# A change to a kernel

A Trainium2 kernel in Tile. Each change is traced through the code before it is run; then its result is given, and at the end why.

## The inputs

From the reference program:

~~~python
kernel_name = 'mk_rec_standalone_d1_rec_eca47e'
def setup_inputs(seed: int = 0):
    np.random.seed(seed)
    _w = jnp.asarray
    def _rec_inputs():
        import jax
        import jax.numpy as jnp
        _rk = jax.random.key(seed)
        r_x = -0.000520686 + 1.00062 * jax.random.normal(jax.random.fold_in(_rk, 1), (4096, 32, 16), jnp.float32)
        return r_x
    r_x = _rec_inputs()
    def _L0_rec_setup():
        import jax, jax.numpy as jnp
        import numpy as np
        EPS = 1e-05
        ROWS, FIELDS, EMB = (4096, 32, 16)
        def _batchnorm(h, gamma, beta):
            mean = jnp.mean(h, axis=(0, 2), keepdims=True)
            var = jnp.var(h, axis=(0, 2), keepdims=True)
            return (h - mean) * jax.lax.rsqrt(var + EPS) * gamma[None, :, None] + beta[None, :, None]
        def _cin_layer(out, x, W, b, gamma, beta):
            r, _, e = x.shape
            h = jnp.einsum('rne,rfe->rnfe', out, x).reshape(r, -1, e)
            h = jnp.einsum('rce,oc->roe', h, W) + b[None, :, None]
            return _batchnorm(h, gamma, beta)
        key = jax.random.key(seed)
        k = jax.random.split(key, 5)
        x = jax.random.normal(k[0], (ROWS, FIELDS, EMB), dtype=jnp.float32)
        W1 = jax.random.normal(k[1], (128, 1024), dtype=jnp.float32) * (1.0 / np.sqrt(1024))
        b1 = jax.random.normal(k[2], (128,), dtype=jnp.float32) * 0.01
        W2 = jax.random.normal(k[3], (128, 2048), dtype=jnp.float32) * (1.0 / np.sqrt(2048))
        b2 = jax.random.normal(k[4], (128,), dtype=jnp.float32) * 0.01
        g1 = jnp.ones((128,), jnp.float32)
        beta1 = jnp.zeros((128,), jnp.float32)
        g2 = jnp.ones((128,), jnp.float32)
        beta2 = jnp.zeros((128,), jnp.float32)
        return {'x': x, 'W1': W1, 'b1': b1, 'g1': g1, 'beta1': beta1, 'W2': W2, 'b2': b2, 'g2': g2, 'beta2': beta2}
    _L0_rec_all = _L0_rec_setup()
    _L0_rec_in = {k: v for k, v in _L0_rec_all.items() if k in ('W1', 'b1', 'g1', 'beta1', 'W2', 'b2', 'g2', 'beta2', )}
    del _L0_rec_all
    return {
        "r_x": r_x,
        "L0_rec_W1": _L0_rec_in["W1"],
        "L0_rec_b1": _L0_rec_in["b1"],
        "L0_rec_g1": _L0_rec_in["g1"],
        "L0_rec_beta1": _L0_rec_in["beta1"],
        "L0_rec_W2": _L0_rec_in["W2"],
        "L0_rec_b2": _L0_rec_in["b2"],
        "L0_rec_g2": _L0_rec_in["g2"],
        "L0_rec_beta2": _L0_rec_in["beta2"],
    }
~~~

## The kernel

This version passes the check below.

~~~python
from contextlib import ExitStack, nullcontext
import concourse.bass as bass
import concourse.tile as tile
from concourse import mybir
from concourse._compat import with_exitstack
FP = mybir.dt.float32
AF = mybir.ActivationFunctionType
ALU = mybir.AluOpType
AX = mybir.AxisListType
P = 128
ROWS, FIELDS, EMB = 4096, 32, 16
SITES = ROWS * EMB
HALF = SITES // 2
T = 512
NC = HALF // T
NT = 2 * NC
RT = T // EMB
KEEP = 64
EPS = 1e-5
WRAP = 48
GROUP = 8
SG = 20
LAST = 4
STAGES = (3, 0, 1, 2)
DIFF = 16
BEGIN = 6
ENDING = 4
@with_exitstack
def tile_cin(ctx: ExitStack, tc: tile.TileContext, xa, xb, xr, w1, w1m, w2, bn, out):
    nc = tc.nc
    const = ctx.enter_context(tc.tile_pool(name="const", bufs=1))
    dram = ctx.enter_context(tc.tile_pool(name="dram", bufs=1, space=bass.MemoryType.DRAM))
    sums = ctx.enter_context(tc.tile_pool(name="sums", bufs=1))
    spool = ctx.enter_context(tc.tile_pool(name="spool", bufs=2))
    epool = ctx.enter_context(tc.tile_pool(name="epool", bufs=2))
    xpool = ctx.enter_context(tc.tile_pool(name="xpool", bufs=1))
    bpool = ctx.enter_context(tc.tile_pool(name="bpool", bufs=2))
    apool = ctx.enter_context(tc.tile_pool(name="apool", bufs=6))
    psum = ctx.enter_context(tc.tile_pool(name="psum", bufs=6, space=bass.MemoryType.PSUM))
    factors = ctx.enter_context(tc.tile_pool(name="factors", bufs=2, space=bass.MemoryType.PSUM))
    low, high = slice(0, KEEP), slice(KEEP, P)
    def load_bn():
        bn_sb = const.tile([P, 6], FP, tag="bn", name="bn_sb")
        nc.scalar.dma_start(bn_sb, bn)
        return bn_sb
    eps = const.tile([P, 1], FP, tag="eps", name="eps")
    nc.vector.memset(eps, EPS)
    nc.scalar.activation(const.tile([P, 1], FP, tag="sd", name="table"), eps, AF.Sqrt)
    class Stats:
        def __init__(self, name, tiles, more):
            self.name = name
            full, rest = divmod(tiles - LAST, SG)
            self.sizes = [SG] * full + [rest] * (rest > 0) + [LAST]
            n = len(self.sizes)
            self.groups = const.tile([P, n + more, 3], FP, tag=f"groups{name}", name=f"groups{name}")
            self.more = self.groups[:, n:]
            for g, size in enumerate(self.sizes):
                nc.vector.memset(self.groups[:, g, 0:1], float(size * T))
            self.group = self.at = 0
        def add(self, h):
            if self.at == 0:
                self.stats = spool.tile([P, SG, 6], FP, tag=f"stats{self.name}", name=f"stats{self.name}")
            nc.vector.bn_stats(self.stats[:, self.at, :], h)
            self.at += 1
            if self.at == self.sizes[self.group]:
                group = self.groups[:, self.group]
                nc.vector.bn_aggr(group[:, 1:3], self.stats[:, : self.at].rearrange("p a b -> p (a b)"))
                nc.vector.tensor_scalar(group[:, 2:3], group[:, 2:3], float(self.at * T), None, ALU.mult)
                self.at = 0
                self.group += 1
    class ScaleShift:
        def __init__(self, ss, rows, groups, gamma, beta, factor=1.0):
            self.groups = groups.rearrange("p a b -> p (a b)")[rows]
            self.gamma, self.beta, self.factor, self.ss = gamma[rows], beta[rows], factor, ss[rows]
            mv = const.tile([P, 2], FP, tag="mv", name="mv")
            columns = (const.tile([P, 1], FP, tag=tag, name=tag) for tag in ("sd", "ve", "mean", "r", "c", "rg"))
            self.mv = mv[rows]
            self.sd, self.half_ve, self.mean, self.r, self.c, self.rg = (column[rows] for column in columns)
            self.eps = eps[rows]
        def moments(self):
            return nc.vector.bn_aggr(self.mv, self.groups)
        def root(self):
            return nc.scalar.activation(self.sd, self.mv[:, 1:2], AF.Sqrt, bias=self.eps)
        def negatives(self):
            nc.vector.tensor_scalar(self.half_ve, self.mv[:, 1:2], EPS, -0.5, ALU.add, ALU.mult)
            return nc.vector.tensor_scalar(self.mean, self.mv[:, 0:1], -self.factor, None, ALU.mult)
        def inverse(self):
            nc.vector.reciprocal(self.r, self.sd)
            return nc.vector.tensor_scalar(self.c, self.r, self.r, self.half_ve, ALU.mult, ALU.mult)
        def scaled(self):
            return nc.scalar.activation(self.rg, self.r, AF.Identity, scale=self.gamma)
        def results(self):
            nc.vector.tensor_scalar(self.ss[:, 0:1], self.c, 1.5, self.rg, ALU.add, ALU.mult)
            return nc.vector.tensor_scalar(self.ss[:, 1:2], self.mean, self.ss[:, 0:1], self.beta, ALU.mult, ALU.add)
        def all(self):
            for step in (self.moments, self.root, self.negatives, self.inverse, self.scaled, self.results):
                step()
    def load_a(c, i):
        a = apool.tile([P, 2 * T], FP, tag="a", name="a")
        nc.sync.dma_start(a, hs[c][16 * i : 16 * (i + 1), :].unsqueeze(1).to_broadcast([16, 8, 2 * T]))
        return a
    def load_b(c):
        b = bpool.tile([P, 4, T], FP, tag="b", name="b")
        at = xb.offset + 2 * c * WRAP * T
        nc.sync.dma_start(b, bass.AP(xb.tensor, at, [[0, 16], [4 * T, 8], [1, 4 * T]]))
        return b
    def load_bx(c):
        bx = bpool.tile([P, 4, T], FP, tag="bx", name="bx")
        at = xb.offset + ((2 * c + 1) * WRAP + 2) * T
        nc.sync.dma_start(bx[:, 2:4], bass.AP(xb.tensor, at, [[0, 16], [4 * T, 8], [1, 2 * T]]))
        d = diffs[c // DIFF][c % DIFF * 8 : (c % DIFF + 1) * 8, :]
        to = bx[:, 0:2].rearrange("p q t -> p (q t)")
        nc.sync.dma_start(to, d.unsqueeze(0).to_broadcast([16, 8, 2 * T]))
        return bx
    xs = xpool.tile([P, 2, 2 * T], FP, tag="x", name="xs")
    xd = xpool.tile([P, 2 * T], FP, tag="xd", name="xd")
    def load_x(g, k):
        at = xb.offset + ((2 * DIFF * g + 1) * WRAP + 2 * k) * T
        nc.sync.dma_start(xs[:, k], bass.AP(xb.tensor, at, [[2 * WRAP * T, DIFF], [4 * T, 8], [1, 2 * T]]))
    def negate(part):
        x = xs[:, 0, part * T : (part + 1) * T]
        return nc.scalar.activation(x, x, AF.Identity, scale=-1.0)
    def difference(part):
        to = slice(part * T // 2, (part + 1) * T // 2)
        return nc.vector.tensor_reduce(xd[:, to], xs[:, :, to].rearrange("p k t -> p t k"), AX.X, ALU.add)
    def store_difference(g):
        return nc.scalar.dma_start(diffs[g], xd)
    EARLY = [(12, lambda: load_x(0, 1)), (16, lambda: load_x(0, 0)), (41, lambda: store_difference(0))]
    EARLY += [(30 + 2 * k, lambda k=k: negate(k)) for k in range(2)]
    EARLY += [(34 + 2 * k, lambda k=k: difference(k)) for k in range(4)]
    EARLY += [(72, lambda: load_b(0)), (80, lambda: load_bx(0))]
    EARLY += [(88 + 8 * k, lambda i=i: load_a(0, i)) for k, i in enumerate(STAGES)]
    early = []
    loads = []
    def loaded(c):
        if c == 0:
            b, bx, *a = early[-6:]
        else:
            with tc.issue_after(loads[-1].ins):
                b, bx = load_b(c), load_bx(c)
                a = [load_a(c, i) for i in STAGES]
        return dict(zip(STAGES, a)), b, bx
    lasts = {}
    def queue(engine, make):
        with tc.issue_after(lasts[engine].ins) if engine in lasts else nullcontext():
            lasts[engine] = make()
        return lasts[engine]
    ones = epool.tile([P, T], FP, tag="ed", name="ones")
    nc.vector.memset(ones, 1.0)
    begun = factors.tile([P, T], FP, tag="f", name="begun")
    for _ in range(BEGIN):
        nc.tensor.matmul(begun, ones[:, :P], ones, start=True, stop=True)
    select = bpool.tile([KEEP, 4, 16, 8], FP, tag="b", name="select")
    nc.gpsimd.memset(select, 1.0)
    nc.gpsimd.affine_select(
        out=select,
        in_=select,
        pattern=[[-16, 4], [-1, 16], [0, 8]],
        compare_op=ALU.is_equal,
        fill=0.0,
        base=0,
        channel_multiplier=1,
    )
    spread = const.tile([KEEP, P], FP, tag="spread", name="spread")
    block = const.tile([KEEP, 4], FP, tag="block", name="block")
    hs = [dram.tile([KEEP, 2 * T], FP, tag=f"h{c}", name=f"h{c}") for c in range(NC)]
    diffs = [dram.tile([P, 2 * T], FP, tag=f"x{g}", name=f"x{g}") for g in range(NC // DIFF)]
    d1 = sums.tile([P, ROWS // 2], FP, tag="sum", name="d1")
    stats1 = Stats(1, NT - ENDING, 2 * ENDING)
    ss1 = const.tile([P, 2], FP, tag="ss1", name="ss1")
    with ExitStack() as one:
        lpool = one.enter_context(tc.tile_pool(name="lpool", bufs=4))
        rpool = one.enter_context(tc.tile_pool(name="rpool", bufs=1))
        opool = one.enter_context(tc.tile_pool(name="opool", bufs=2))
        kpool = one.enter_context(tc.tile_pool(name="kpool", bufs=3))
        zpool = one.enter_context(tc.tile_pool(name="zpool", bufs=4))
        wpool = one.enter_context(tc.tile_pool(name="wpool", bufs=1))
        def load_rem(g):
            r = rpool.tile([P, 2 * T], FP, tag="r", name="r")
            with tc.issue_after(loads[-1].ins) if loads else nullcontext():
                nc.sync.dma_start(r, bass.AP(xr.tensor, xr.offset + g * P * 2 * T, [[2 * T, P], [1, 2 * T]]))
            return r
        def load_main(t):
            a = lpool.tile([P, 2 * T], FP, tag="a", name="a")
            nc.sync.dma_start(
                a, bass.AP(xa.tensor, xa.offset + t * FIELDS * 2 * T, [[2 * T, FIELDS], [0, 4], [1, 2 * T]])
            )
            b = lpool.tile([P, 2 * T], FP, tag="b", name="b")
            at_b = bass.AP(xb.tensor, xb.offset + (t * WRAP + 2) * T, [[T, FIELDS], [4 * T, 4], [1, 2 * T]])
            loads.append(nc.sync.dma_start(b, at_b))
            return a, b
        w1_sb = wpool.tile([P, 6, P], FP, tag="w1", name="w1_sb")
        nc.scalar.dma_start(w1_sb, w1)
        w1m_sb = zpool.tile([P, 6, P], FP, tag="z", name="w1m_sb")
        nc.scalar.dma_start(w1m_sb, w1m)
        bn_sb = load_bn()
        w2_sb = const.tile([P, 16, P], FP, tag="w2", name="w2_sb")
        s_sb = const.tile([P, 4, 4, 2, KEEP], FP, tag="s", name="s_sb")
        neg_sb = const.tile([P, 2, 2, KEEP], FP, tag="neg", name="neg_sb")
        b1, g1, beta1, b2, g2, beta2 = (bn_sb[:, k : k + 1] for k in range(6))
        nc.gpsimd.tensor_tensor(w1_sb, w1_sb, w1m_sb, ALU.add)
        def combine_weights():
            w = w2_sb.rearrange("p (i j) o -> p i j o", j=4)
            a11, a21, a12, a22 = (w[:, :, j : j + 2, m] for j in (0, 2) for m in (low, high))
            s1, s2, s3, s4 = (s_sb[:, k] for k in range(4))
            minus = []
            for q in range(2):
                minus.append((neg_sb[:, q, 0], a21[:, STAGES[0], q], a11[:, STAGES[0], q], ALU.subtract))
                nc.vector.tensor_scalar(neg_sb[:, q, 1], a21[:, STAGES[0], q], -1.0, None, ALU.mult)
            for to, x, y, op in (
                (s1, a21, a22, ALU.add),
                (s2, s1, a11, ALU.subtract),
                (s3, a11, a21, ALU.subtract),
                (s4, a12, s2, ALU.subtract),
                *minus,
            ):
                nc.vector.tensor_tensor(to, x, y, op)
        pss = {}
        eds = {}
        late_evictions = []
        kept = {}
        def finish(t):
            c, half = divmod(t, 2)
            ps = pss.pop(t)
            to = slice(half * KEEP, (half + 1) * KEEP)
            if half == 0:
                eds[c] = epool.tile([P, T], FP, tag="ed", name="ed")
                kept[c] = kpool.tile([KEEP, 2 * T], FP, tag="h", name="kept")
            ed = eds[c]
            e = opool.tile([P, T], FP, tag="e", name="e")
            nc.scalar.activation(e, ps, AF.Identity, bias=b1)
            stats1.add(e)
            h = kept[c]
            nc.scalar.activation(h[:, half * T : (half + 1) * T], ps[:KEEP, :], AF.Identity, bias=b1[:KEEP])
            if half == 1:
                nc.scalar.dma_start(hs[c], kept.pop(c))
            done = nc.scalar.activation(ed[to, :], ps[KEEP:, :], AF.Identity, bias=b1[KEEP:])
            if half == 1:
                sum_direct(c)
            return done
        def sum_direct(c):
            return nc.vector.tensor_reduce(
                d1[:, c * RT : (c + 1) * RT],
                eds.pop(c).rearrange("p (r e) -> p r e", e=EMB),
                AX.X,
                ALU.add,
            )
        def leftovers(r):
            zr = rpool.tile([P, T], FP, tag="zr", name="zr")
            nc.vector.tensor_tensor(zr, r[:, :T], r[:, T:], ALU.mult)
            return zr
        def add_leftovers(t, zr):
            for k in range(4):
                rows = slice(32 * k, 32 * (k + 1))
                ended = t == k == 0
                nc.tensor.matmul(
                    pss[t + k], w1_sb[rows, 4 + t % GROUP // 4, :], zr[rows, :], start=not ended, stop=ended
                )
        def multiply_main(z, a, b, k):
            n = k.stop - k.start
            return nc.vector.tensor_tensor(
                z[:, k],
                a.rearrange("p (a t) -> p a t", a=2)[:, k].unsqueeze(2).to_broadcast([P, n, 2, T]),
                b.rearrange("p (b t) -> p b t", b=2).unsqueeze(1).to_broadcast([P, n, 2, T]),
                ALU.mult,
            )
        ending = NT - ENDING
        main = [load_main(0)]
        r = load_rem(0)
        for t in range(NT - ENDING):
            s = t % GROUP
            if s == 4 and t + 4 < NT:
                r = load_rem(t // GROUP + 1)
            if t + 1 < NT:
                main.append(load_main(t + 1))
            if s == 0 and t > 0:
                zr = leftovers(r)
            z = zpool.tile([P, 2, 2, T], FP, tag="z", name="z")
            for k in (slice(0, 1), slice(1, 2)) if t == 0 else (slice(0, 2),):
                product = multiply_main(z, *main[0], k)
            main.pop(0)
            if t == 0:
                with tc.issue_after(product.ins):
                    zr = leftovers(r)
            if s % 4 == 0:
                for k in range(4):
                    pss[t + k] = psum.tile([P, T], FP, tag="ps", name="ps")
            if s % 4 == 0 and t > 0:
                add_leftovers(t, zr)
            for m in range(4):
                nc.tensor.matmul(
                    pss[t], w1_sb[:, m, :], z[:, m // 2, m % 2, :], start=(t == m == 0), stop=(t > 0 and m == 3)
                )
            if t == 0:
                add_leftovers(t, zr)
            if t > 0 and t < ending - 1:
                evicted = finish(t - 1)
            if t == 20:
                combine_weights()
                b1_swapped = const.tile([P, 1], FP, tag="b1s", name="b1_swapped")
                for x, y in ((low, high), (high, low)):
                    nc.vector.tensor_copy(b1_swapped[x], b1[y])
            if t == 0:
                continue
            with tc.issue_after(loads[-1].ins), tc.issue_after(product.ins), tc.issue_after(evicted.ins):
                if t == 12:
                    nc.vector.tensor_reduce(spread, select.rearrange("k i n f -> k (n f) i"), AX.X, ALU.max)
                if t == 14:
                    nc.vector.tensor_reduce(block, select.rearrange("k i n f -> k i (n f)"), AX.X, ALU.max)
                if t == 6:
                    nc.sync.dma_start(w2_sb, w2)
                for at, load in EARLY:
                    if t == at:
                        early.append(load())
        half_of = (low, high)
        def matmul(ps, w, z, start, stop):
            queue("pe", lambda: nc.tensor.matmul(ps, w, z, start=start, stop=stop))
        def add_halves(banks, zs, direct, ks, begun, ended):
            for m in range(4):
                for k in ks:
                    matmul(
                        banks[k][half_of[(k + direct) % 2]],
                        w1_sb[:, m, half_of[direct]],
                        zs[k][:, m // 2, m % 2, :],
                        m == 0 and not begun,
                        m == 3 and ended,
                    )
        def add_leftovers_halves(banks, zr, direct, begun):
            for k in range(ENDING):
                rows = slice(32 * k, 32 * (k + 1))
                to = banks[k][half_of[(k + direct) % 2]]
                matmul(to, w1_sb[rows, 5, half_of[direct]], zr[rows, :], k not in begun, k in begun)
        zs = []
        for k in range(ENDING):
            if k + 1 < ENDING:
                main.append(load_main(ending + k + 1))
            zs.append(zpool.tile([P, 2, 2, T], FP, tag="z", name="z"))
            queue("dve", lambda: multiply_main(zs[k], *main.pop(0), slice(0, 2)))
        with tc.issue_after(lasts["dve"].ins):
            for t in (ending - 2, ending - 1):
                evicted = finish(t)
        banks = [psum.tile([P, T], FP, tag="ps", name="ps") for _ in range(ENDING)]
        add_leftovers_halves(banks, zr, 0, ())
        for c in range(NC - ENDING // 2, NC):
            ks = tuple(2 * c + half - ending for half in range(2))
            add_halves(banks, zs, 0, ks, True, True)
            h = kpool.tile([KEEP, 2 * T], FP, tag="h", name="kept")
            for half, k in enumerate(ks):
                at = half_of[half]
                to = h[:, half * T : (half + 1) * T]
                bias = (b1, b1_swapped)[half][at]
                with tc.issue_after(evicted.ins):
                    queue("act", lambda: nc.scalar.activation(to, banks[k][at], AF.Identity, bias=bias))
                stats = stats1.more[low, 2 * k : 2 * k + 2].rearrange("p a b -> p (a b)")
                queue("dve", lambda: nc.vector.bn_stats(stats, to))
            nc.scalar.dma_start(hs[c], h)
        kept_ss = ScaleShift(ss1, low, stats1.groups, g1, beta1)
        queue("dve", kept_ss.moments)
        queue("act", kept_ss.root)
        queue("dve", kept_ss.negatives)
        queue("dve", kept_ss.inverse)
        queue("act", kept_ss.scaled)
        queue("dve", kept_ss.results)
        blocks = const.tile([KEEP, 4, 2], FP, tag="blocks", name="blocks")
        queue(
            "dve",
            lambda: nc.vector.tensor_tensor(
                blocks,
                block.unsqueeze(2).to_broadcast([KEEP, 4, 2]),
                ss1[low, 0:2].unsqueeze(1).to_broadcast([KEEP, 4, 2]),
                ALU.mult,
            ),
        )
        keep_ps = factors.tile([P, 4, 2], FP, tag="f", name="keep_ps")
        keep = const.tile([P, 4, 2], FP, tag="keep", name="keep")
        for c in range(NC - ENDING // 2, NC):
            eds[c] = epool.tile([P, T], FP, tag="ed", name="ed")
            ks = tuple(2 * c + half - ending for half in range(2))
            if c < NC - 1:
                add_halves(banks, zs, 1, ks, False, False)
                add_leftovers_halves(banks, zr, 1, ks)
                matmul(keep_ps, spread, blocks, True, True)
                queue("dve", lambda: nc.vector.tensor_copy(keep, keep_ps))
            else:
                add_halves(banks, zs, 1, ks, True, True)
            for half, k in enumerate(ks):
                at = half_of[1 - half]
                bias = (b1, b1_swapped)[half][at]
                to = eds[c][half_of[half]]
                def evict(to=to, at=at, bias=bias, k=k):
                    return nc.scalar.activation(to, banks[k][at], AF.Identity, bias=bias)
                if c < NC - 1:
                    queue("act", evict)
                else:
                    late_evictions.append(evict)
    direct = const.tile([P, 2], FP, tag="direct", name="direct")
    def direct_factors():
        for half in range(2):
            for k, factor in enumerate((1.0, float(EMB))):
                to = direct[half * KEEP : (half + 1) * KEEP, k : k + 1]
                last = nc.scalar.activation(to, ss1[high, k : k + 1], AF.Identity, scale=factor)
        return last
    def scale_direct(part):
        d = d1[:, part * T : (part + 1) * T]
        return nc.scalar.activation(d, d, AF.Identity, scale=direct[:, 0:1], bias=direct[:, 1:2])
    def write_direct():
        for half in range(2):
            nc.sync.dma_start(
                out[:KEEP, half * (ROWS // 2) : (half + 1) * (ROWS // 2)],
                d1[half * KEEP : (half + 1) * KEEP, :],
            )
    z2pool = ctx.enter_context(tc.tile_pool(name="z2pool", bufs=3))
    tpool = ctx.enter_context(tc.tile_pool(name="tpool", bufs=2))
    cpool = ctx.enter_context(tc.tile_pool(name="cpool", bufs=1))
    d2 = sums.tile([P, 2, NC, RT], FP, tag="sum2", name="d2")
    MOST = NC - 2
    groups_x = const.tile([P, 5, 3], FP, tag="groupsx", name="groups_x")
    groups2 = const.tile([P, 2, 5, 3], FP, tag="groups2", name="groups2")
    for group in (groups_x, groups2[:, 0]):
        nc.vector.memset(group[:, 0, 0:1], float(MOST * T))
    groups_of = (groups_x, groups2[:, 0])
    squares = const.tile([P, 2, MOST], FP, tag="squares", name="squares")
    totals = const.tile([P, 2, 4], FP, tag="totals", name="totals")
    first = const.tile([P, 2, 6], FP, tag="first", name="first")
    center = const.tile([P, 2, 1], FP, tag="center", name="center")
    moments = const.tile([P, 2, 4], FP, tag="moments", name="moments")
    unread = cpool.tile([P, T], mybir.dt.bfloat16, tag="unread", name="unread")
    def find_center():
        for s in range(2):
            done = nc.vector.bn_aggr(moments[:, s, 0:2], first[:, s])
        return done
    def add_square(c, s, e):
        return nc.scalar.activation(
            unread, e[:, s], AF.Square, bias=center[:, s], accum_out=squares[:, s, c : c + 1]
        )
    def sum_up(to, source, scale=1.0):
        return nc.scalar.activation(
            unread[:, : source.shape[-1]], source, AF.Identity, scale=scale, accum_out=to
        )
    def add_total(g, s):
        d = d2[:, s, 16 * g : min(16 * (g + 1), MOST)].rearrange("p c r -> p (c r)")
        return sum_up(totals[:, s, g : g + 1], d)
    def most(s):
        n = MOST * T
        mean, total, off, square = (moments[:, s, k : k + 1] for k in range(4))
        group = groups_of[s][:, 0]
        yield lambda: sum_up(total, totals[:, s], scale=1.0 / n)
        yield lambda: sum_up(square, squares[:, s])
        yield lambda: nc.scalar.activation(group[:, 1:2], total, AF.Identity)
        yield lambda: nc.scalar.activation(off, total, AF.Square, bias=center[:, s])
        yield lambda: nc.scalar.activation(group[:, 2:3], off, AF.Identity, scale=float(-n), bias=square)
    def swap_group(which):
        for x, y in ((low, high), (high, low)):
            last = nc.scalar.activation(groups2[x, 1, which], groups_x[y, which], AF.Identity)
        return last
    beta2_emb = const.tile([P, 1], FP, tag="beta2e", name="beta2_emb")
    nc.scalar.activation(beta2_emb, beta2, AF.Identity, scale=float(EMB))
    b2_swapped = const.tile([P, 1], FP, tag="b2s", name="b2_swapped")
    for x, y in ((low, high), (high, low)):
        nc.vector.tensor_copy(b2_swapped[x], b2[y])
    direct_stats = const.tile([P, ENDING // 2, 6], FP, tag="dstats", name="direct_stats")
    direct_ss = ScaleShift(ss1, high, stats1.groups, g1, beta1)
    def stats_direct(k):
        for half, rows in enumerate((low, high)):
            to = stats1.more[high, 4 * k + 2 * half : 4 * k + 2 * half + 2].rearrange("p a b -> p (a b)")
            source = direct_stats[rows, k]
            sums_left.append(lambda to=to, source=source: nc.scalar.activation(to, source, AF.Identity))
        return nc.vector.bn_stats(direct_stats[:, k], eds[NC - ENDING // 2 + k])
    def moments_direct():
        direct_ss.moments()
        sums_left.append(direct_ss.root)
        return direct_ss.negatives()
    def inverse_direct():
        sums_left.append(direct_ss.scaled)
        return direct_ss.inverse()
    idle = [lambda k=k: stats_direct(k) for k in range(ENDING // 2)]
    idle += [lambda c=c: sum_direct(c) for c in range(NC - ENDING // 2, NC)]
    idle += [moments_direct, inverse_direct, direct_ss.results]
    def dve(make):
        return queue("dve", make)
    def act(to, source, **scale_bias):
        return queue("act", lambda: nc.scalar.activation(to, source, AF.Identity, **scale_bias))
    def add(to, x, y):
        return dve(lambda: nc.vector.tensor_tensor(to, x, y, ALU.add))
    def multiply(z, a, b):
        a = a.unsqueeze(1).unsqueeze(1).to_broadcast([P, 2, 2, T])
        dve(lambda: nc.vector.tensor_tensor(z, a, b.rearrange("p (k q) t -> p k q t", k=2), ALU.mult))
    def multiply_part(z, a, b, q):
        a = a.unsqueeze(1).to_broadcast([P, 2, T])
        dve(lambda: nc.vector.tensor_tensor(z[:, :, q], a, b.rearrange("p (k q) t -> p k q t", k=2)[:, :, q], ALU.mult))
    def factor(a, i, half):
        f = factors.tile([P, T], FP, tag="f", name="f")
        act(f, a[:, half * T : (half + 1) * T], scale=keep[:, i, 0:1], bias=keep[:, i, 1:2])
        return f
    def weights(i, q):
        w = [w2_sb[:, 4 * i + j, m] for j in (q, 2 + q) for m in (low, high)]
        return w + [s_sb[:, k, i, q, :] for k in range(4)]
    class Sums:
        def __init__(self):
            banks = [psum.tile([P, T], FP, tag="ps", name=name) for name in ("x21", "x62", "x34", "x57")]
            x21, x62, x34, x57 = self.banks = banks
            self.of = {
                0: x21[low], 1: x21[high], 6: x62[low], 2: x62[high], 3: x34[low], 4: x34[high], 5: x57[low], 7: x57[high]
            }
            self.started = set()
        def matmul(self, x, w, b, stop=False):
            start = x not in self.started
            self.started.add(x)
            queue("pe", lambda: nc.tensor.matmul(self.of[x], w, b, start=start, stop=stop))
    def sum_products(z, b11):
        t2 = tpool.tile([P, 2, T], FP, tag="t2", name="t2")
        t14 = tpool.tile([P, 2, 2, T], FP, tag="t14", name="t14")
        queue("pool", lambda: nc.gpsimd.tensor_tensor(t2[:, 0], z[:, 1, 0], z[:, 0, 0], ALU.add))
        add(t2[:, 1], z[:, 1, 1], b11)
        twice = t2.unsqueeze(1).to_broadcast([P, 2, 2, T])
        queue("pool", lambda: nc.gpsimd.tensor_tensor(t14, z[:, 2:4], twice, ALU.subtract))
        return t2, t14
    class Stage:
        def __init__(self, sums_, i, z, t, ends):
            self.sums, self.ends = sums_, ends
            self.w = [weights(i, q) for q in range(2)]
            self.b11, self.t3, self.b22, self.b21 = ([z[:, k, q] for q in range(2)] for k in range(4))
            if t is not None:
                t2, t14 = t
                self.t2, self.t1, self.t4 = ([x[:, q] for q in range(2)] for x in (t2, t14[:, 0], t14[:, 1]))
        def one(self, x, k, b, q):
            self.sums.matmul(x, self.w[q][k], b[q], self.ends and q == 1)
        def ordinary(self):
            for q in range(2):
                a11, a21, a12, a22, s1, s2, s3, s4 = self.w[q]
                minus_s3, minus_a21 = (neg_sb[:, q, k] for k in range(2))
                for x, u, y, v in ((3, s4, 2, a11), (5, s1, 4, a21)):
                    self.sums.matmul(x, u, self.b22[q])
                    self.sums.matmul(y, v, self.b11[q])
                for x, u, y, v in ((3, minus_s3, 2, a12), (5, minus_a21, 4, a22)):
                    self.sums.matmul(x, u, self.t3[q])
                    self.sums.matmul(y, v, self.b21[q])
        def x2(self):
            for q, x in ((1, 0), (0, 2)):
                self.sums.matmul(x, self.w[q][2], self.b21[q], self.ends)
        def x31(self):
            for q in range(2):
                self.one(3, 7, self.b22, q)
                self.one(1, 0, self.b11, q)
        def x67(self):
            for q in range(2):
                self.one(6, 5, self.t2, q)
                self.one(7, 6, self.t3, q)
        def x54(self):
            for q in range(2):
                self.one(5, 4, self.t1, q)
                self.one(4, 3, self.t4, q)
    def combine(c, sums_):
        x21, x62, x34, x57 = sums_.banks
        both = cpool.tile([P, T], FP, tag="both", name="both")
        act(both[low], x21[high])
        act(both[high], x21[high], bias=b2_swapped[high])
        e = cpool.tile([P, 2, T], FP, tag="e", name="e")
        act(e[high, 0], x21[low])
        yield
        add(both, both, x62)
        yield
        u2 = cpool.tile([P, T], FP, tag="u2", name="u2")
        act(u2[low], both[low], bias=b2[low])
        act(u2[high], both[low], bias=b2_swapped[low])
        yield
        u3 = cpool.tile([P, T], FP, tag="u3", name="u3")
        add(u3, u2, x57)
        yield
        act(e[low, 0], u3[high])
        act(x57[high], both[high])
        yield
        add(e[:, 1], u3, x34)
        add(e[:, 0], e[:, 0], x57)
        yield
        if c == 0:
            for s in range(2):
                dve(lambda: nc.vector.bn_stats(first[:, s], e[:, s]))
            dve(find_center)
            for s in range(2):
                act(center[:, s], moments[:, s, 0:1], scale=-1.0)
        if c < MOST:
            queue("act", lambda: add_square(c, 0, e))
        else:
            at = slice(1 + 2 * (c - MOST), 3 + 2 * (c - MOST))
            for s in range(2):
                stats = groups_of[s][:, at].rearrange("p a b -> p (a b)")
                dve(lambda: nc.vector.bn_stats(stats, e[:, s]))
                if s == 0:
                    queue("act", lambda: swap_group(at))
        yield
        if c < MOST:
            queue("act", lambda: add_square(c, 1, e))
        yield
        dve(
            lambda: nc.vector.tensor_reduce(
                d2[:, :, c, :], e.rearrange("p s (r e) -> p s r e", e=EMB), AX.X, ALU.add
            )
        )
        if c % 16 == 15 or c == MOST - 1:
            sums_left.extend(lambda s=s: add_total(c // 16, s) for s in range(2))
        if c == MOST - 1:
            for s in range(2):
                sums_left.extend(most(s))
            sums_left.append(lambda: swap_group(slice(0, 1)))
        yield
    sums_left = late_evictions
    steps, steps_before = iter(()), iter(())
    waiting = None
    following = loaded(0)
    f1 = factor(following[0][STAGES[0]], STAGES[0], 0)
    for c in range(NC):
        raw, b, bx = following
        sums_ = Sums()
        g = c // DIFF + 1
        if g < NC // DIFF:
            if c % DIFF == 2:
                with tc.issue_after(loads[-1].ins):
                    for k in range(2):
                        load_x(g, k)
            if c % DIFF == 4:
                for k in range(2):
                    queue("act", lambda: negate(k))
                idle += [lambda k=k: difference(k) for k in range(4)]
            if c % DIFF == 13:
                queue("act", lambda: store_difference(g))
        for k, i in enumerate(STAGES):
            z = z2pool.tile([P, 4, 2, T], FP, tag="zz", name="zz")
            t = None
            if c == k == 0:
                f2 = factor(raw[i], i, 1)
                for q in range(2):
                    multiply_part(z[:, 0::3], f1, b, q)
                    multiply_part(z[:, 1:3], f2, bx, q)
            else:
                multiply(z[:, 0::3], f1, b)
                if k == 1:
                    next(steps, None)
                f2 = factor(raw[i], i, 1)
                b11 = factors.tile([P, T], FP, tag="f", name="b11")
                act(b11, z[:, 0, 1])
                if k == 1:
                    next(steps, None)
                multiply(z[:, 1:3], f2, bx)
                t = sum_products(z, b11)
            if k == 0:
                next(steps_before, None)
            elif k < 3:
                next(steps, None)
            elif idle:
                dve(idle.pop(0))
            if k < 3:
                f1 = factor(raw[STAGES[k + 1]], STAGES[k + 1], 0)
            elif c + 1 < NC:
                following = loaded(c + 1)
                f1 = factor(following[0][STAGES[0]], STAGES[0], 0)
            next(steps, None)
            for _ in range(min(len(sums_left), 4 if c == NC - 1 else 1)):
                queue("act", sums_left.pop(0))
            stage = Stage(sums_, i, z, t, k == 3)
            if waiting:
                waiting.x54()
            if c == k == 0:
                stage.ordinary()
            else:
                stage.x2()
                stage.x31()
                stage.x67()
            if c > 0 or k > 0:
                waiting = stage
            if c == 9 and k == 2:
                queue("act", direct_factors)
            if 10 <= c < 14 and k == 2:
                queue("act", lambda: scale_direct(c - 10))
            if c == 15 and k == 2:
                with tc.issue_after(loads[-1].ins):
                    write_direct()
        steps, steps_before = combine(c, sums_), steps
    waiting.x54()
    assert not sums_left and not idle
    next(steps_before)
    for _ in range(8):
        next(steps)
    ss2 = const.tile([P, 2], FP, tag="ss2", name="ss2")
    ScaleShift(ss2, slice(0, P), groups2.rearrange("p s g k -> p (s g) k"), g2, beta2_emb, float(EMB)).all()
    swapped = const.tile([P, 2], FP, tag="swapped", name="swapped")
    dx, dy = (d2[:, s].rearrange("p c r -> p (c r)") for s in range(2))
    part = ROWS // 4
    def write(engine, d, k, places):
        for half, m, first in places:
            at = first + k * part
            to = out[KEEP + m * KEEP : KEEP + (m + 1) * KEEP, at : at + part]
            engine.dma_start(to, d[half, k * part : (k + 1) * part])
    def scale(d, k, ss):
        d = d[:, k * part : (k + 1) * part]
        dve(lambda: nc.vector.tensor_scalar(d, d, ss[:, 0:1], ss[:, 1:2], ALU.mult, ALU.add))
    in_x = ((low, 1, ROWS // 2), (high, 0, 0))
    in_y = ((high, 1, 0), (low, 0, ROWS // 2))
    scale(dy, 0, ss2)
    write(nc.sync, dy, 0, in_y)
    act(swapped[low], ss2[high])
    act(swapped[high], ss2[low])
    act(dx[:, :part], dx[:, :part], scale=swapped[:, 0:1], bias=swapped[:, 1:2])
    write(nc.scalar, dx, 0, in_x)
    with tc.issue_after(lasts["dve"].ins):
        next(steps)
    scale(dy, 1, ss2)
    write(nc.sync, dy, 1, in_y)
    scale(dx, 1, swapped)
    write(nc.scalar, dx, 1, in_x)
def kernel(**inputs):
    import numpy as np
    import concourse.bacc as bacc
    from concourse.bass_utils import run_bass_kernel_spmd
    x = np.asarray(inputs["r_x"])
    w1 = np.asarray(inputs["L0_rec_W1"])
    w2 = np.asarray(inputs["L0_rec_W2"])
    xt = x.transpose(1, 0, 2).reshape(FIELDS, 2, NC, T).transpose(2, 1, 0, 3).reshape(NT, FIELDS, T)
    n = np.arange(FIELDS)
    xa = np.stack([xt, xt[:, (n + 2) % FIELDS]], axis=2)
    xb = xt[:, np.arange(WRAP) % FIELDS]
    xr = np.stack([xt[:, :16], xt[:, 16:]], axis=2).reshape(NT // GROUP, GROUP // 4, 4, 16, 2, T)
    xr = xr.transpose(0, 2, 1, 3, 4, 5).reshape(NT // GROUP, P, 2, T)
    w1nf = w1.reshape(P, FIELDS, FIELDS)
    w1t = np.zeros((P, 6, P), w1.dtype)
    w1m = np.zeros((P, 6, P), w1.dtype)
    for a in range(2):
        for b in range(2):
            for g in range(4):
                i, j = (n + 2 * a) % FIELDS, (n + 4 * g + 2 + b) % FIELDS
                w1t[4 * n + g, 2 * a + b] = w1nf[:, i, j].T
                if (i != j).all():
                    w1m[4 * n + g, 2 * a + b] = w1nf[:, j, i].T
    lo = np.arange(16)
    for q in range(4):
        for u in range(2):
            w1t[32 * q + 16 * u + lo, 4 + u] = w1nf[:, lo, lo + 16].T
            w1m[32 * q + 16 * u + lo, 4 + u] = w1nf[:, lo + 16, lo].T
    w2t = np.ascontiguousarray(w2.reshape(P, 4, 16, 8, 4).transpose(2, 3, 1, 4, 0)).reshape(P, 16, P)
    bn = np.stack(
        [np.asarray(inputs[f"L0_rec_{k}"]) for k in ("b1", "g1", "beta1", "b2", "g2", "beta2")], axis=1
    )
    nc = bacc.Bacc("TRN2", target_bir_lowering=False, num_devices=1)
    arrays, args = {}, []
    for name, a in (("xa", xa), ("xb", xb), ("xr", xr), ("w1", w1t), ("w1m", w1m), ("w2", w2t), ("bn", bn)):
        a = np.ascontiguousarray(a)
        arrays[f"in_{name}"] = a
        args.append(
            nc.dram_tensor(f"in_{name}", a.shape, mybir.dt.from_np(a.dtype), kind="ExternalInput").ap()
        )
    out = nc.dram_tensor("out", (KEEP + P, ROWS), FP, kind="ExternalOutput").ap()
    with tile.TileContext(nc) as tc:
        tile_cin(tc, *args, out)
    r = run_bass_kernel_spmd(nc, [arrays], core_ids=[0])
    return np.ascontiguousarray(r.results[0]["out"].T)
~~~

## The check

Each version is built for the chip and then run in the instruction-level simulator with its race detector on. The run must end, and the outputs must be finite and agree with the reference within bounds. A version can fail by a data race, a semaphore race, a deadlock, NaN or inf, wrong values, a read of memory that it has not written, or a refusal by the build. The simulator fills memory that was never written with NaN and refuses most reads of bytes that still belong to an earlier tile. Tile gives a tile its slot at its first write; tiles of one tag take their slots in the order in which the code first writes them, while other ready work may be reordered; a deadlock over slots is found when the kernel is built.

## Change 1, to the kernel above

~~~diff
--- before.py
+++ after.py
@@ -507,10 +507,12 @@
             start = x not in self.started
             self.started.add(x)
             queue("pe", lambda: nc.tensor.matmul(self.of[x], w, b, start=start, stop=stop))
-    def sum_products(z, b11):
+    def sum_first(z):
         t2 = tpool.tile([P, 2, T], FP, tag="t2", name="t2")
+        queue("pool", lambda: nc.gpsimd.tensor_tensor(t2[:, 0], z[:, 1, 0], z[:, 0, 0], ALU.add))
+        return t2
+    def sum_rest(z, b11, t2):
         t14 = tpool.tile([P, 2, 2, T], FP, tag="t14", name="t14")
-        queue("pool", lambda: nc.gpsimd.tensor_tensor(t2[:, 0], z[:, 1, 0], z[:, 0, 0], ALU.add))
         add(t2[:, 1], z[:, 1, 1], b11)
         twice = t2.unsqueeze(1).to_broadcast([P, 2, 2, T])
         queue("pool", lambda: nc.gpsimd.tensor_tensor(t14, z[:, 2:4], twice, ALU.subtract))
@@ -571,6 +573,10 @@
         act(x57[high], both[high])
         yield
         add(e[:, 1], u3, x34)
+        yield
+        if 0 < c < MOST:
+            queue("act", lambda: add_square(c, 1, e))
+        yield
         add(e[:, 0], e[:, 0], x57)
         yield
         if c == 0:
@@ -580,7 +586,8 @@
             for s in range(2):
                 act(center[:, s], moments[:, s, 0:1], scale=-1.0)
         if c < MOST:
-            queue("act", lambda: add_square(c, 0, e))
+            for s in range(2 if c == 0 else 1):
+                queue("act", lambda: add_square(c, s, e))
         else:
             at = slice(1 + 2 * (c - MOST), 3 + 2 * (c - MOST))
             for s in range(2):
@@ -588,9 +595,6 @@
                 dve(lambda: nc.vector.bn_stats(stats, e[:, s]))
                 if s == 0:
                     queue("act", lambda: swap_group(at))
-        yield
-        if c < MOST:
-            queue("act", lambda: add_square(c, 1, e))
         yield
         dve(
             lambda: nc.vector.tensor_reduce(
@@ -642,13 +646,12 @@
                 if k == 1:
                     next(steps, None)
                 multiply(z[:, 1:3], f2, bx)
-                t = sum_products(z, b11)
-            if k == 0:
-                next(steps_before, None)
-            elif k < 3:
-                next(steps, None)
-            elif idle:
+                t2 = sum_first(z)
+            next(steps_before if k == 0 else steps, None)
+            if k == 3 and idle:
                 dve(idle.pop(0))
+            if c > 0 or k > 0:
+                t = sum_rest(z, b11, t2)
             if k < 3:
                 f1 = factor(raw[STAGES[k + 1]], STAGES[k + 1], 0)
             elif c + 1 < NC:
@@ -679,7 +682,7 @@
     waiting.x54()
     assert not sums_left and not idle
     next(steps_before)
-    for _ in range(8):
+    for _ in range(9):
         next(steps)
     ss2 = const.tile([P, 2], FP, tag="ss2", name="ss2")
     ScaleShift(ss2, slice(0, P), groups2.rearrange("p s g k -> p (s g) k"), g2, beta2_emb, float(EMB)).all()
~~~

### Trace

1. The diff, hunk by hunk.
 - `sum_products` becomes `sum_first(z)` (Pool writes `t2[:, 0]`) and `sum_rest(z, b11, t2)` (DVE writes `t2[:, 1]`, Pool writes `t14`). Tags `t2` and `t14` and their shapes stay.
 - `combine`: after `add(e[:, 1], u3, x34)` come a yield, a square of `e[:, 1]` for `0 < c < MOST`, and another yield, then `add(e[:, 0], e[:, 0], x57)`.
 - The later square block handles s = 0, and both s when c == 0.
 - The old separate segment for square 1 goes.
 - The stage loop calls `next` once at every k, now between `sum_first` and `sum_rest`. The idle pop at k = 3 follows it.
 - The tail loop goes from 8 to 9.

2. Segments of `combine`, counted by hand.
 - Before: (1) `both`, `e[high, 0]`; (2) add x62; (3) u2; (4) u3; (5) `e[low, 0]`, `x57[high]`; (6) both e adds; (7) statistics, square 0; (8) square 1; (9) reduce. That is nine.
 - After: 1 to 5 are the same; (6) add `e[:, 1]`; (7) square 1; (8) add `e[:, 0]`; (9) statistics, square 0; (10) reduce. That is ten, each ending in a yield.

3. Do the calls match ten? In loop c, `steps` is the combine of c-1.
 - k = 0: the first call goes to `steps_before`, and the one after `f1` runs segment 1.
 - k = 1: the two `if k == 1` calls run 2 and 3, the middle call 4, the last 5.
 - k = 2: 6 and 7. k = 3: 8 and 9.
 - Loop c+1, k = 0: `steps_before` runs 10.

 At the end, combine(62) has run 9, and `next(steps_before)` runs its tenth. `range(9)` runs 1 to 9 of combine(63), and the `next(steps)` under `issue_after` runs its tenth. No StopIteration arises. Segment 9 of 63 writes the last groups before `ScaleShift(ss2, ...)` reads them.

4. First trip, c = 0 and k = 0: is any name unbound? `t = None` stands, the if branch defines neither `t2` nor `b11`, and `if c > 0 or k > 0` skips `sum_rest`. The `next` gets an empty iterator with a default. `stage.ordinary()` needs no t. At k = 1 the else branch sets `t2` and `b11` before use, and `return t2, t14` is kept.

5. Are squares taken with an unwritten `center`?
 - For combine(0), segment 7 does nothing. Segment 9 issues both `bn_stats`, `find_center`, both center activations, then both squares.
 - It runs in loop 1 at k = 3. Combine(1) segment 7 runs in loop 2 at k = 2, so the center is written.
 - Columns 0 to 61 of `squares` are filled for both s, with NC = 64 and MOST = 62. `most(s)` is appended by combine(61) segment 10, in loop 63 at k = 0, after all of them.

6. Does the early square read `e[:, 1]` before its value? Segment 6 writes all of it, `add(e[:, 1], u3, x34)`, and segment 7 reads it as a tracked SBUF dependency. Segment 8 writes only `e[:, 0]`, which the square does not touch. The halves of `e[:, 0]` come from segments 1 and 5, both ahead of 8.

7. `e` has one slot in `cpool`. Combine(c-1) segment 10 is issued at k = 0 of loop c+1, and combine(c) writes `e[high, 0]` in segment 1, later in that stage. The readers in segments 7, 9 and 10 all come first. `both`, `u2` and `u3` are last read by segment 6 and rewritten one loop later.

8. PSUM banks: six slots with four per `Sums`.
 - In loop c, the new x21 and x62 take the two spare slots. The new x34 needs the old x21, whose last read is segment 1. The new x57 needs the old x62, read in segment 2 at k = 1.
 - The old x34 and x57 serve loop c+1. Their last reads are segments 6 (k = 2) and 8 (k = 3, formerly k = 2). Segment 8 is still issued before loop c+1 first writes x21 and x62.
 - `act(x57[high], both[high])` is segment 5, and nothing rewrites that bank before segment 8.

9. Could the moved DVE instructions make a cycle? The `add(t2[:, 1], ...)` now queues behind a combine step.
 - At k = 0 that step is the reduce, which needs only e.
 - At k = 1 it is segment 4, which needs u2 (ACT, segment 3, already issued) and x57. x57 needs `waiting.x54()` of the previous k = 3, which heads PE's queue at this loop's k = 0, ahead of the `x67` that waits for segment 2.
 - That x54 reads the previous stage's t14, issued earlier.
 - At k = 2 segment 6 needs the same x54 and u3.
 - At k = 3 segment 8 needs segment 5, issued at k = 1.

 All of these wait on instructions issued earlier.

10. `factors` holds two slots, with order f1, f2, b11, next f1. b11 takes f1's slot after the first multiply. The next f1 takes f2's after the second multiply, which is still ahead of it. The next f2 takes b11's after `add(t2[:, 1], z[:, 1, 1], b11)`, which still precedes that f2 in code. The ACT queue gives b11, then f1, so b11's reader needs nothing later.

11. `tpool` has two slots per tag, and Pool writes t2 earlier than t14.
 - t2 of stage N needs x67 of N-2 finished. For N at k = 2 that x67 waits on segment 2 of k = 1, already issued.
 - t14 of N needs x54 of N-2, issued with stage N-1.
 - z2pool's three slots need readers up to N-3. At k = 3 this is x67 of k = 0, released likewise.

12. Pool neighbours: `sum_first` reads z and writes `t2[:, 0]`, and `t14` reads z and t2 over the same partitions. The Trainium skill's GPSIMD engine reference warns that consecutive Pool instructions are no barrier between Q7 cores when one reads partitions that a different core wrote. Here each core reads its own 16 partitions. `t2[:, 1]` comes from DVE through a tracked dependency. No Pool operand is in PSUM, since b11 is read by DVE.

13. Idle and `sums_left`: idle still pops once per k = 3, after the step. The reduce segment appends at the same place as before, k = 0. The 13 entries from combine(61) (2 totals, 10 from `most`, 1 swap) fit the 16 pops of loop 63, so the assert holds. `difference` and `stats_direct` keep their places relative to their ACT producers, which were issued earlier.

14. Last reduce: combine(63) segment 10 writes columns of c = 63. `scale(dy, 0, ss2)` covers 1024 columns, c = 0 to 31, and part 1 is scaled after the reduce. Sums are reordered only between independent instructions, so values stay.

15. The riskiest access is the square of `e[:, 1]` one segment after its add. It is closed by segment 6 writing it whole and by `0 < c` guarding the center. The step count is closed by `range(9)` plus the k = 3 call. No fault was found, and a pass is forecast.

Verdict before the run: it passes the check (chance of passing: 94 in 100).

### Result

The version passed the check.

## Why change 1 passed

A near version read memory that it had not written, or went out of bounds:

~~~text
RuntimeError: Attempt to read data for sbuf tensor groups2_2812 (id: 717) accessed memory that's partially uninitialized
~~~

From that version to this one:

~~~diff
--- before.py
+++ after.py
@@ -683,5 +683,5 @@
     assert not sums_left and not idle
     next(steps_before)
-    for _ in range(8):
+    for _ in range(9):
         next(steps)
     ss2 = const.tile([P, 2], FP, tag="ss2", name="ss2")
~~~

The change splits `combine` into ten segments instead of nine, so the place most easily broken is the tail, where the generator is advanced by hand. Inside the loop, the added middle call at k = 3 absorbs the extra segment: nine are run per trip and the tenth by `steps_before`. After the loop, `range(9)` runs segments 1 to 9 of combine(63), and the `next(steps)` under `tc.issue_after` runs the tenth, the reduce.

The near version had `range(8)`. Segment 9, which for c = 63 writes the groups `slice(3, 5)` through `bn_stats` and `swap_group(at)`, would then be issued only after `ScaleShift(ss2, ...)`. Its `moments` step runs `bn_aggr` over all of `groups2`, in which entries 3 and 4 of both s are still unwritten. The message names `groups2` as partially uninitialized; it gives no instruction, but this `bn_aggr` is the only instruction in the code that reads `groups2`. The rule comes from the code and the check: every group must be written before the aggregate. By the code, the last reduce of `d2` would also never be issued there.

The early square is safe: segment 6 writes all of `e[:, 1]`, segment 8 touches only `e[:, 0]`, and `0 < c` keeps it behind `center`. The simulator pass settles nothing about the chip.

The trace in hindsight. The forecast was right. Step 3 decided it, with step 2 supplying the ten segments: it placed segment 9 inside `range(9)` and ahead of the read of `groups2`, exactly what the near version lacks. Recounted: segment 1 at k = 0, 2 to 5 at k = 1, 6 and 7 at k = 2, 8 and 9 at k = 3, 10 at the next k = 0; 13 queued sums against 16 pops. The run agrees with the build and slot reasoning of steps 8 to 11 for this version, though it does not show each wait separately. Step 12's argument about Pool cores rests on the skill page and equal partitions, and was not run on a chip.

To carry over. When a yield is added to a generator that is advanced by hand, recount every `next` in the loop and in the tail, and check that the segment which writes a statistic still comes before the code that reads it.
